# A change to a kernel

A Trainium2 kernel in raw Bass. Each change is traced through the code before it is run; then its result is given, and at the end why.

## The inputs

From the reference program:

~~~python
kernel_name = 'mk_flamingo_gated_d1_seqx_r4_f7a218'
~~~

The reference program's inputs, by name, type and shape:

~~~text
x: float32 [16, 112, 256]
ctx_1024: float32 [16, 375, 256]
mask_BxS2_bk0: bool [16, 375]
g_xattn: float32 [1]
g_ffn: float32 [1]
L0_xattn_ln_x_w: float32 [256]
L0_xattn_ln_x_b: float32 [256]
L0_xattn_ln_l_w: float32 [256]
L0_xattn_ln_l_b: float32 [256]
L0_xattn_Wq: float32 [256, 512]
L0_xattn_Wkv: float32 [256, 1024]
L0_xattn_q_scale: float32 [64]
L0_xattn_k_scale: float32 [64]
L0_xattn_Wo: float32 [512, 256]
L0_xattn_ln_o_w: float32 [256]
L0_xattn_ln_o_b: float32 [256]
L0_ffn_Wg: float32 [256, 8]
L0_ffn_W1: float32 [8, 256, 1024]
L0_ffn_b1: float32 [8, 1024]
L0_ffn_W2: float32 [8, 1024, 256]
L0_ffn_b2: float32 [8, 256]
~~~

## The kernel

This version passes the check below. Parts that the changes do not touch are left out, as marked.

~~~python
from contextlib import ExitStack
import concourse.bass as bass
from concourse import mybir
ALU = mybir.AluOpType
ACT = mybir.ActivationFunctionType
AX = mybir.AxisListType
F32 = mybir.dt.float32
F32R = mybir.dt.float32r
BF16 = mybir.dt.bfloat16
F16 = mybir.dt.float16
I32 = mybir.dt.int32
U32 = mybir.dt.uint32
U8 = mybir.dt.uint8
P = 128
# ... lines 15 to 22 left out
    def __init__(self, half, par, batches, steady=False):
        self.half, self.par, self.steady = half, par, steady
        self.s = s = 2 * half + par
        self.norm = steady or 0 <= s + 2 < batches
        self.project = steady or 0 <= s + 1 < batches
        self.heads = steady or 0 <= s < batches
        self.tail = steady or 0 <= s - 1 < batches
        self.gate = steady or 0 <= s - 2 < batches
    def at(self, k):
        return self.s + k, (self.par + k) % 2, self.half + (self.par + k) // 2
# ... lines 33 to 35 left out
):
    B, S, D = x.shape
    M = ctx_1024.shape[1]
    DH = q_scale.shape[0]
    INNER = Wq.shape[1]
    H = INNER // DH
    E, _, FF = W1.shape
    KD = D // P
    KI = INNER // P
# ... lines 45 to 47 left out
    KEYS = M + S
    KT = 4
    KR = (KEYS + KT - 1) // KT
    KP = KR * KT
# ... lines 52 to 55 left out
    TRIES = 3
    BITS = 16
# ... lines 58 to 75 stand in the diff
        return start + sum(len(t_present(Slot(s // 2, s % 2, B), bank)) for s in range(2, slot.s))
# ... lines 77 to 89 stand in the diff
            return
        eng.wait_ge(sem, count)
    def run_slots(eng, do):
        for slot in FIRST:
# ... lines 94 to 97 left out
        for slot in LAST:
            do(slot)
    with ExitStack() as stack:
        def sb(name, shape, dt=F32):
            return stack.enter_context(nc.sbuf_tensor(name, shape, dt))
        def ps(name, shape, dt=F32):
            return stack.enter_context(nc.psum_tensor(name, shape, dt))
        def sem(name):
            return stack.enter_context(nc.semaphore(name))
# ... lines 107 to 117 left out
        wg = sb("wg", [P, KD, E])
        gains = sb("gains", [P, 2])
        tanhs = sb("tanhs", [P, 2])
        qk = sb("qk", [P, 2])
# ... lines 122 to 128 stand in the diff
        carry = sb("carry", [S, P, 5], BF16)
        ids_i = sb("ids_i", [S, B * E], I32)
        tok_i = sb("tok_i", [S, B * E], I32)
# ... lines 132 to 135 left out
        wkv = sb("wkv", [P, 2, KD, 2 * INNER], F32R)
        wq = sb("wq", [P, 2, KD, INNER], F32R)
# ... lines 138 to 151 left out
        var_eps2 = sb("var_eps2", [P, 1])
        rstd2 = sb("rstd2", [P, 1])
# ... lines 154 to 165 stand in the diff
        qT = sb("qT", [P, 2, 2, KI, S], F32R)
        qT_low = sb("qT_low", [P, 2, KI, S], F32R)
        V = sb("V", [P, 2, KT, INNER])
        nm = sb("nm", [S, 2, KP])
# ... lines 170 to 176 left out
        oT = sb("oT", [P, 2, KI, S], F32R)
# ... lines 178 to 186 left out
        x2T = sb("x2T", [P, KD, S])
# ... lines 188 to 215 left out
        eqT = sb("eqT", [S, P], BF16)
        chosenT = sb("chosenT", [S, P], BF16)
# ... lines 218 to 223 stand in the diff
        idx = sb("idx", [S, 2, ST], I32)
        idx_y = sb("idx_y", [S, 2, ST], I32)
# ... lines 226 to 238 left out
        bankK = ps("bankK", [P, 512])
        bankV = ps("bankV", [P, 512])
# ... lines 241 to 245 left out
        small_in = sem("small_in")
# ... lines 247 to 249 left out
        x1_out = [sem("x1_out0"), sem("x1_out1")]
# ... lines 251 to 256 stand in the diff
        waited = sem("waited")
# ... lines 258 to 268 left out
        t_full, t_free = [sem("t_full0"), sem("t_full1")], [sem("t_free0"), sem("t_free1")]
        k_full, k_free = sem("k_full"), sem("k_free")
        kn_done = sem("kn_done")
        sq_done, ss_done, max_done, rn_done = sem("sq_done"), sem("ss_done"), sem("max_done"), sem("rn_done")
        v_full, v_free = sem("v_full"), sem("v_free")
        nm_done = sem("nm_done")
        s_full, neg_done, exp_done = sem("s_full"), sem("neg_done"), sem("exp_done")
        p_full, p_free = sem("p_full"), sem("p_free")
        pv_done = sem("pv_done")
# ... lines 278 to 299 left out
        w1_high, w1_low, w2_high, w2_low = sem("w1_high"), sem("w1_low"), sem("w2_high"), sem("w2_low")
# ... lines 301 to 307 stand in the diff
        wo_raw = raw2[:, KD * INNER:KD * INNER + KI * D].rearrange("p (k n) -> p k n", k=KI)
        SIDES = (slice(0, DH), slice(DH, P))
        def pieces(n, width, flat=False):
            if flat:
                return lambda bank: bank[:, 0:n * width]
            return lambda bank: bank[:, 0:n * width].rearrange("p (c k) -> p c k", c=n)
        def products(out, lhs, rhs, first, last):
            for n, (a, b) in enumerate(((0, 0), (0, 1), (1, 0))):
                mm = nc.tensor.matmul(out, lhs(a), rhs(b), start=first and n == 0, stop=last and n == 2)
            return mm
        @block.sync
        def _(sp):
            def load_raw(slot, k):
                b, par, n = slot.at(k)
                wait_for(sp, z0_done, b - 1)
                wait_for(sp, xn_done, b - 1)
                sp.dma_start(ctx_in[:, par, :, :], ctx_1024[b].rearrange("(p r) d -> p r d", r=R)).then_inc(raw_in[par], 16)
                sp.dma_start(x_in[:, par, :], x[b]).then_inc(raw_in[par], 16)
            def load_res(slot, k):
                b, par, n = slot.at(k)
                wait_for(sp, x1_done, b - 1)
                sp.dma_start(x_res[:, par, :], x[b]).then_inc(res_in[par], 16)
            for par in range(2):
                sp.sem_inc(x1_out[par], 16)
                sp.sem_inc(x2_out[par], 16)
            start = Slot(0, 0, B)
            load_raw(start, 0)
            for n, row in enumerate((ln_x_w, ln_x_b)):
                sp.dma_start(ctx_w[:, n, :], row.partition_broadcast(P)).then_inc(rows_in, 16)
            for n, row in enumerate((ln_l_w, ln_l_b)):
                sp.dma_start(lat_w[:, n, :], row.partition_broadcast(P)).then_inc(rows_in, 16)
            sp.dma_start(wkv_raw, Wkv.rearrange("(k p) n -> p k n", p=P)).then_inc(wkv_in, 16)
            load_raw(start, 1)
            sp.dma_start(wq_raw, Wq.rearrange("(k p) n -> p k n", p=P)).then_inc(wq_in, 16)
            for n, row in enumerate((ln_o_w, ln_o_b)):
                sp.dma_start(o_w[:, n, :], row.partition_broadcast(P)).then_inc(small_in, 16)
            for n, g in enumerate((g_xattn, g_ffn)):
                sp.dma_start(gains[:, n:n + 1], g.partition_broadcast(P)).then_inc(small_in, 16)
            for n, s_ in enumerate((q_scale, k_scale)):
                for half in range(P // DH):
                    sp.dma_start(qk[half * DH:(half + 1) * DH, n:n + 1], s_.rearrange("(p o) -> p o", o=1)).then_inc(qk_in, 16)
            sp.dma_start(mask8[:, :], mask.rearrange("b m -> (b m)").partition_broadcast(S)).then_inc(mask_in, 16)
# ... lines 350 to 356 stand in the diff
                    b, par, n = slot.at(-2)
                    wait_for(sp, x2_done, b + 1)
                    sp.dma_start(tokens.rearrange("(b t) d -> b t d", t=S)[b], x2[:, par, :]).then_inc(x2_out[par], 16)
                if slot.steady or 2 <= slot.s + 4 < B:
                    load_raw(slot, 4)
                if slot.tail:
                    b, par, n = slot.at(-1)
                    wait_for(sp, x1_done, b + 1)
                    sp.dma_start(out[b], x1[:, par, :]).then_inc(x1_out[par], 16)
# ... lines 366 to 369 left out
            sp.wait_ge(w_low, 3)
            sp.dma_start(raw1[:, :].rearrange("p (k n) -> p k n", k=KD), W1[0].rearrange("(k p) n -> p k n", p=P)).then_inc(w1_in, 16)
            sp.dma_start(raw2[:, :].rearrange("p (k n) -> p k n", k=KF), W2[0].rearrange("(k p) n -> p k n", p=P)).then_inc(w2_in, 16)
            with sp.Fori(LOOP[0], LOOP[1] - 1) as half:
                for par in range(2):
# ... lines 375 to 380 stand in the diff
                wait_for(sp, w2_low, e)
                sp.dma_start(raw2[:, :].rearrange("p (k n) -> p k n", k=KF), W2[e].rearrange("(k p) n -> p k n", p=P)).then_inc(w2_in, 16)
            with sp.Fori(1, E) as e:
                load_expert(e)
        @block.gpsimd
        def _(pool):
# ... lines 387 to 391 left out
            nc.gpsimd.iota(tok_i[:, :], [[0, B * E]], base=0, channel_multiplier=1).then_inc(iota_done, 1)
            pool.wait_ge(pool_set, 1)
            def do(slot):
# ... lines 395 to 409 left out
                def rnorms(m):
                    b, _, _ = slot.at(1)
                    rows = KR if m < KT else S
                    wait_for(pool, ss_done, 5 * b + m + 1)
                    settle(pool)
                    nc.gpsimd.tensor_scalar(ss_max[0:rows, m, :], ss[0:rows, m, :], L2_EPS ** 2, None, ALU.max).then_inc(max_done, 1)
                    wait_for(pool, max_done, 5 * b + m + 1)
                    nc.gpsimd.tensor_tensor(rnorm[0:rows, m, :], ss_max[0:rows, m, :], minus_half[0:rows, 0:H], ALU.pow).then_inc(rn_done, 1)
                def context_times():
# ... lines 419 to 427 stand in the diff
                    b, _, _ = slot.at(2)
                    wait_for(pool, zc_mul, b + 1)
                    b_row = ctx_w[0:CP, 1:2, :].to_broadcast([CP, R, D])
                    nc.gpsimd.tensor_tensor(z[0:CP, 0:R, :], z[0:CP, 0:R, :], b_row, ALU.add).then_inc(zc_done, 1)
                def latents_rstd():
                    b, _, _ = slot.at(2)
                    wait_for(pool, mv2_done, b + 1)
                    settle(pool)
                    nc.gpsimd.tensor_scalar(var_eps2[0:S, :], mean_var2[0:S, 1:2], LN_EPS, None, ALU.add).then_inc(eps2_done, 1)
                    wait_for(pool, eps2_done, b + 1)
                    nc.gpsimd.tensor_tensor(rstd2[0:S, :], var_eps2[0:S, :], minus_half[0:S, 0:1], ALU.pow).then_inc(rstd2_done, 1)
                def latents_affine():
                    b, _, _ = slot.at(2)
                    wait_for(pool, z0x_done, b + 1)
                    nc.gpsimd.tensor_tensor(z[0:S, R, :], z0[0:S, R, :], lat_w[0:S, 0, :], ALU.mult).then_inc(zl_mul, 1)
                    wait_for(pool, zl_mul, b + 1)
                    nc.gpsimd.tensor_tensor(z[0:S, R, :], z[0:S, R, :], lat_w[0:S, 1, :], ALU.add).then_inc(zl_done, 1)
                def output_rstd():
                    b, par, n = slot.at(-1)
                    wait_for(pool, wo_mv, b + 1)
                    settle(pool)
                    nc.gpsimd.tensor_scalar(ve_o[:, :], mv_o[:, 1:2], LN_EPS, None, ALU.add).then_inc(wo_eps, 1)
                    wait_for(pool, wo_eps, b + 1)
                    nc.gpsimd.tensor_tensor(rstd_o[:, :], ve_o[:, :], minus_half[0:S, 0:1], ALU.pow).then_inc(wo_rstd, 1)
                def residual():
# ... lines 453 to 458 left out
                    nc.gpsimd.tensor_tensor(x1[:, par, :], x1[:, par, :], o_w[0:S, 1, :], ALU.add).then_inc(yb_done, 1)
# ... lines 460 to 478 stand in the diff
                if slot.norm:
                    context_times()
                if slot.project:
# ... lines 482 to 497 stand in the diff
                wait_for(pool, ext_full, 2 * (e - 1))
# ... lines 499 to 564 left out
            for par in range(2):
                pool.wait_ge(y_out[par], 16 * ST * (E // 2))
        @block.scalar
        def _(act):
            act.wait_ge(wkv_in, 16)
            nc.scalar.activation(wkv[:, 0, :, :], wkv_raw, ACT.Copy).then_inc(w_high, 1)
            act.wait_ge(wq_in, 16)
            nc.scalar.activation(wq[:, 0, :, :], wq_raw, ACT.Copy).then_inc(w_high, 1)
            def small_products():
                act.wait_ge(small_in, 16 * N_SMALL)
                nc.scalar.activation(tanhs[:, :], gains[:, :], ACT.Tanh).then_inc(tanh_done, 1)
                act.wait_ge(wo_in, 16)
                nc.scalar.activation(wo[:, 0, :, :], wo_raw, ACT.Copy).then_inc(w_high, 1)
            def empty_t(slot, name, dst, cols):
                bank = t_bank_of(name)
                wait_for(act, t_full[bank], t_number(slot, name))
                nc.scalar.activation(dst, cols(bankT[bank]), ACT.Copy).then_inc(t_free[bank], 1)
            def high_t(slot, name, dst, cols, **kw):
                bank = t_bank_of(name)
                wait_for(act, t_full[bank], t_number(slot, name))
                nc.scalar.activation(dst, cols(bankT[bank]), ACT.Copy, **kw).then_inc(t_high, 1)
            def take_k(slot, m):
                b, _, _ = slot.at(1)
                rows = KR if m < KT else S
# ... lines 589 to 599 stand in the diff
                wait_for(act, t_full[t_bank_of(f"kT{t}")], t_number(slot, f"kT{t}"))
                for side, rows in enumerate(SIDES):
                    last = nc.scalar.activation(kT[rows, par, side, :, t * KR:(t + 1) * KR],
                                                pieces(KI, KR)(bankT[t_bank_of(f"kT{t}")])[rows], ACT.Copy)
                last.then_inc(t_high, 1)
            def empty_q(slot):
                b, par, _ = slot.at(1)
                wait_for(act, qk_done, 1)
                wait_for(act, t_full[t_bank_of("qT")], t_number(slot, "qT"))
                for side, rows in enumerate(SIDES):
                    last = nc.scalar.activation(qT[rows, par, side, :, :], pieces(KI, S)(bankT[t_bank_of("qT")])[rows],
                                                ACT.Copy, scale=qk_scale[rows, 0:1])
                last.then_inc(t_high, 1)
            def repeat_q(slot):
                b, par, _ = slot.at(1)
                wait_for(act, t_high, high_number(slot, "qT"))
                for side, rows in enumerate(SIDES):
                    last = nc.scalar.activation(qT[SIDES[1 - side], par, side, :, :],
                                                qT[rows, par, side, :, :].bitcast(F32), ACT.Copy)
                last.then_inc(q_twice, 1)
            def exp(slot, h):
                b, par, _ = slot.at(0)
                wait_for(act, neg_done, H * b + h + 1)
                wait_for(act, p_full, H * b + h - 1)
# ... lines 624 to 627 left out
            def empty_p(n, h):
                wait_for(act, p_full, n)
                wait_for(act, pv_done, n - 2)
                nc.scalar.activation(pT[0:KR, h % 2, :, :],
                                     bankP[0:KR, 0:KT * S].rearrange("p (t s) -> p t s", t=KT),
                                     ACT.Copy).then_inc(p_free, 1)
            def do(slot):
# ... lines 635 to 663 stand in the diff
                    if h == 0 and slot.tail:
                        empty_p(H * b, H - 1)
                    if h > 0 and slot.heads:
                        empty_p(H * b + h, h - 1)
# ... lines 668 to 688 stand in the diff
                act.wait_ge(t_free[bank], T_ALL[bank])
            nc.scalar.activation(sig[:, :], logits[:, :], ACT.Sigmoid).then_inc(sig_done, 1)
            def highs(e, par):
                wait_for(act, w1_in, 16 * (e + 1))
                wait_for(act, h_full, KF * (e - 1))
                nc.scalar.activation(w1[:, par, 0, :, :].rearrange("p k n -> p (k n)"), raw1[:, :], ACT.Copy).then_inc(w1_high, 1)
                wait_for(act, w2_in, 16 * (e + 1))
                wait_for(act, y_full, 2 * (e - 1))
                nc.scalar.activation(w2[:, par, 0, :, :].rearrange("p k n -> p (k n)"), raw2[:, :], ACT.Copy).then_inc(w2_high, 1)
            def high_ex(e):
                for kc in range(KD):
                    wait_for(act, ext_full, 2 * e + kc + 1)
                    nc.scalar.activation(exT[:, 0, kc, :], bankX[kc][:, 0:CAP], ACT.Copy).then_inc(ext_high, 1)
# ... lines 702 to 709 left out
            nc.scalar.activation(b1T[:, :], bankT[1][:, 0:E * KF], ACT.Copy).then_inc(b1_done, 1)
# ... lines 711 to 722 left out
        def _(dve):
            dve.wait_ge(iota_done, 1)
            nc.vector.tensor_scalar(ident[:, :], diff[:, :], float(P), None, ALU.is_equal)
# ... lines 726 to 732 stand in the diff
            n_steps = [1]
# ... lines 734 to 775 left out
            def norm_end(slot):
                b, _, _ = slot.at(2)
                wait_for(dve, rstd2_done, b + 1)
                wait_for(dve, zl_mul, b)
                nc.vector.tensor_scalar(z0[0:S, R, :], xn[:, :], mean_var2[0:S, 0:1], rstd2[0:S, :],
                                        ALU.subtract, ALU.mult).then_inc(z0x_done, 1)
            def sum_squares(slot, m):
                b, _, _ = slot.at(1)
                rows = KR if m < KT else S
                wait_for(dve, sq_done, 5 * b + m + 1)
                wait_for(dve, max_done, 5 * (b - 1) + m + 1)
                nc.vector.tensor_reduce(ss[0:rows, m, :], sq[0:rows, m % 2, :].rearrange("p (h d) -> p h d", h=H),
                                        AX.X, ALU.add).then_inc(ss_done, 1)
            def unit(slot, m):
# ... lines 790 to 796 stand in the diff
                        wait_for(dve, t_full[t_bank_of(f"kT{m - 2}")], t_number(slot, f"kT{m - 2}"))
                    dst = kn[0:rows, m % 2, :]
                else:
                    dst = qn[:, :]
                wait_for(dve, k_free, 5 * b + m + 1)
                nc.vector.tensor_tensor(dst.rearrange("p (h d) -> p h d", h=H), src, scale, ALU.mult).then_inc(kn_done, 1)
# ... lines 803 to 808 left out
            def negated(slot, h):
# ... lines 810 to 812 left out
                wait_for(dve, s_full, H * b + h + 1)
                wait_for(dve, exp_done, H * b + h - 1)
# ... lines 815 to 817 left out
            def divide(slot):
                b, par, _ = slot.at(-1)
                wait_for(dve, exp_done, H * (b + 1))
                nc.vector.reciprocal(rden[:, :], den[:, par, :]).then_inc(rden_done, 1)
                wait_for(dve, rden_done, b + 1)
                wait_for(dve, pv_done, H * (b + 1))
                if slot.s is not None and (slot.gate):
                    wait_for(dve, wo_full, b)
                nc.vector.tensor_tensor(on[:, :].rearrange("s (h d) -> s h d", h=H),
                                        bankO[0:S, 0:INNER].rearrange("s (h d) -> s h d", h=H),
                                        rden[:, :].unsqueeze(2).to_broadcast([S, H, DH]), ALU.mult).then_inc(on_done, 1)
            def out_stats(slot):
                b, _, _ = slot.at(-1)
                wait_for(dve, wo_full, b + 1)
                nc.vector.bn_stats(stat_o[:, :], bankV[0:S, 0:D]).then_inc(wo_stat, 1)
# ... lines 833 to 854 left out
            def low_t(slot, name, dst, cols, high):
                bank = t_bank_of(name)
# ... lines 857 to 863 stand in the diff
                bank = t_bank_of(f"kT{t}")
                wait_for(dve, t_high, high_number(slot, f"kT{t}"))
                for side, rows in enumerate(SIDES):
                    last = nc.vector.tensor_tensor(kT[SIDES[1 - side], par, side, :, cols], pieces(KI, KR)(bankT[bank])[rows],
                                                   kT[rows, par, side, :, cols].bitcast(F32), ALU.subtract)
                last.then_inc(t_free[bank], 1)
            def low_q(slot):
                b, par, _ = slot.at(1)
                bank = t_bank_of("qT")
                wait_for(dve, t_high, high_number(slot, "qT"))
                for side, rows in enumerate(SIDES):
                    last = nc.vector.scalar_tensor_tensor(
                        out=qT_low[rows, par, :, :], in0=pieces(KI, S)(bankT[bank])[rows], scalar=qk_scale[rows, 0:1],
                        in1=qT[rows, par, side, :, :].bitcast(F32), op0=ALU.mult, op1=ALU.subtract)
                last.then_inc(t_free[bank], 1)
            def low_o(slot):
                low_t(slot, "oT", oT[:, 1, :, :], pieces(KI, S), oT[:, 0, :, :])
            def low_weights(n, parts, raw):
                dve.wait_ge(w_high, n + 1)
                nc.vector.tensor_tensor(parts[:, 1, :, :], raw, parts[:, 0, :, :].bitcast(F32), ALU.subtract).then_inc(w_low, 1)
            def small_products():
                dve.wait_ge(tanh_done, 1)
                dve.wait_ge(small_in, 16 * N_SMALL)
                nc.vector.tensor_scalar(o_w[:, :, :], o_w[:, :, :], tanhs[:, 0:1], None, ALU.mult).then_inc(const_done, 1)
                dve.wait_ge(w_high, 3)
                nc.vector.tensor_tensor(wo[:, 1, :, :], wo_raw, wo[:, 0, :, :].bitcast(F32), ALU.subtract).then_inc(w_low, 1)
            def do(slot):
                if not slot.steady and slot.s == -1:
# ... lines 892 to 957 stand in the diff
            nc.vector.tensor_scalar(tied[:, :], logits[:, :], SIGMOID_ONE, 0.0, ALU.min, ALU.add).then_inc(tied_done, 1)
# ... lines 959 to 1057 left out
            def results(e, par, n):
# ... lines 1059 to 1061 left out
                for half in range(2):
                    wait_for(dve, y_full, 2 * e + half + 1)
                    nc.vector.tensor_tensor(y_b[:, 2 * half:2 * half + 2, :],
                                            bankY[half][0:S, 0:2 * D].rearrange("s (t d) -> s t d", t=2),
                                            b2_all[:, bass.ds(e, 1), :].to_broadcast([S, 2, D]), ALU.add).then_inc(y_free, 1)
# ... lines 1067 to 1071 left out
            def expert(e, par, n, more=2):
# ... lines 1073 to 1077 left out
                results(e, par, n)
                if more > 1:
# ... lines 1080 to 1085 stand in the diff
            for par in range(2):
                expert(par, par, 0)
            with dve.Fori(1, E // 2 - 1) as n:
# ... lines 1089 to 1094 left out
        def _(pe):
            pe.wait_ge(const_done, 1)
            def t_bank(slot, name):
                bank = t_bank_of(name)
                wait_for(pe, t_free[bank], t_number(slot, name) - 1)
                return bankT[bank], t_full[bank]
# ... lines 1101 to 1107 stand in the diff
                for r in range(R):
                    nc.tensor.transpose(bank[:, r * CP:(r + 1) * CP], z[0:CP, r, kc * P:(kc + 1) * P], ident[0:CP, 0:CP])
# ... lines 1110 to 1121 stand in the diff
                b, _, _ = slot.at(1)
# ... lines 1123 to 1129 stand in the diff
                b, _, _ = slot.at(1)
                if t != 2 or not slot.tail:
                    wait_for(pe, v_free, KT * b + t)
# ... lines 1133 to 1139 stand in the diff
                b, _, _ = slot.at(1)
                wait_for(pe, kn_done, 5 * b + t + 1)
                bank, full = t_bank(slot, f"kT{t}")
                for c in range(KI):
                    last = nc.tensor.transpose(bank[:, c * KR:(c + 1) * KR], kn[0:KR, t % 2, c * P:(c + 1) * P],
                                               ident[0:KR, 0:KR])
                last.then_inc(full, 1)
            def transpose_q(slot):
                b, _, _ = slot.at(1)
                wait_for(pe, kn_done, 5 * b + KT + 1)
                bank, full = t_bank(slot, "qT")
                for c in range(KI):
                    last = nc.tensor.transpose(bank[:, c * S:(c + 1) * S], qn[:, c * P:(c + 1) * P], ident[0:S, 0:S])
                last.then_inc(full, 1)
# ... lines 1154 to 1161 stand in the diff
                nc.tensor.matmul(bankS[0:S, h % 2, 0:KP], qT[:, par, side, h // 2, :], kT[:, par, side, h // 2, :],
                                 start=True, stop=False)
                nc.tensor.matmul(bankS[0:S, h % 2, 0:KP], qT_low[rows, par, h // 2, :], kT[rows, par, side, h // 2, :],
# ... lines 1165 to 1172 left out
            def attend(n, b, par, h):
                wait_for(pe, p_free, n)
                if h == 0:
                    wait_for(pe, on_done, b)
                    wait_for(pe, v_free, KT * (b + 1))
# ... lines 1178 to 1180 left out
                last.then_inc(pv_done, 1)
# ... lines 1182 to 1188 left out
            def project_out(slot):
# ... lines 1190 to 1192 left out
                if slot.project:
                    wait_for(pe, v_free, KT * (b + 2) + 2)
                else:
                    wait_for(pe, v_free, KT * B)
# ... lines 1197 to 1208 left out
            def gate_logits(slot):
                wait_for(pe, small_in, 16 * N_SMALL)
                t_taken(slot, "x2T")
                bank, full = t_bank(slot, "gate")
                for kc in range(KD):
                    last = nc.tensor.matmul(bank[0:S, 0:E], x2T[:, kc, :], wg[:, kc, :], start=(kc == 0), stop=(kc == KD - 1))
                last.then_inc(full, 1)
            def do(slot):
                for h in range(H):
# ... lines 1218 to 1242 stand in the diff
                    if h > 0 and slot.heads:
                        transpose_p(H * b + h, h - 1)
                    if h < 2 and slot.tail:
                        b1_, par1, _ = slot.at(-1)
                        attend(H * b - 1 + h, b1_, par1, H - 2 + h)
                    if h >= 2 and slot.heads:
                        attend(H * b + h - 1, b, par, h - 2)
# ... lines 1250 to 1270 stand in the diff
            run_slots(pe, do)
            pe.wait_ge(tied_done, 1)
# ... lines 1273 to 1288 left out
            nc.tensor.transpose(bankT[1][:, 0:E * KF], b1_rows[:, :], ident[0:E * KF, 0:E * KF]).then_inc(b1_full, 1)
            def find(e, par):
                wait_for(pe, carry_done, e + 1)
                wait_for(pe, gate_sum, 2 * e)
                for b in range(B):
                    if b % HOT == 0:
                        wait_for(pe, hot_done, e * (B // HOT) + b // HOT + 1)
# ... lines 1296 to 1317 left out
            def expert_out(e, par, n):
                wait_for(pe, w2_low, e + 1)
                for half in range(2):
                    wait_for(pe, y_free, 2 * (e - 1) + half + 1)
                    for t in range(2):
                        rows = (2 * half + t) * S
# ... lines 1324 to 1369 left out
~~~

## The check

Each version is built for the chip and then run in the instruction-level simulator with its race detector on. The run must end, and the outputs must be finite and agree with the reference within bounds. A version can fail by a data race, a semaphore race, a deadlock, NaN or inf, wrong values, a read of memory that it has not written, or a refusal by the build. The simulator fills memory that was never written with NaN and refuses most reads of bytes that still belong to an earlier tile.

## Change 1, to the kernel above

~~~diff
--- before.py
+++ after.py
@@ -58,18 +58,19 @@
     assert CP * R == M and ST * S == CAP and B * E == P and KEYS < 512
     tokens = nc.dram_tensor("tokens_scratch", [TOK, D], F32).ap()
     out_rows = out.rearrange("b t d -> (b t) d")
-    T_ORDER = ("xT0", "xT1", "x2T", "oT", "kT0", "gate", "kT1", "kT2", "kT3", "qT")
+    T_ORDER = ("kT0", "oT", "kT1", "kT2", "x2T", "kT3", "xT0", "gate", "qT", "xT1")
     def t_bank_of(name):
         return T_ORDER.index(name) % 2
     def t_present(slot, bank):
         return [n for n in T_ORDER[bank::2]
-                if (slot.tail if n == "oT" else slot.gate if n in ("x2T", "gate") else slot.project)]
+                if (slot.tail if n == "oT" else slot.gate if n in ("x2T", "gate")
+                    else slot.norm if n in ("xT0", "xT1") else slot.project)]
     FIRST = [Slot(-1, 0, B), Slot(-1, 1, B), Slot(0, 0, B), Slot(0, 1, B)]
     LOOP = (1, B // 2 - 1)
     LAST = [Slot(B // 2 - 1, 0, B), Slot(B // 2 - 1, 1, B), Slot(B // 2, 0, B), Slot(B // 2, 1, B)]
     def t_before(slot, bank):
         start = sum(len(t_present(s, bank)) for s in FIRST)
-        if slot.steady or 2 <= slot.s <= B - 1:
+        if slot.steady or 2 <= slot.s <= B - 2:
             return start + (slot.s - 2) * (len(T_ORDER) // 2)
         if slot.s < 2:
             return sum(len(t_present(s, bank)) for s in FIRST if s.s < slot.s)
@@ -77,13 +78,14 @@
     def t_number(slot, name):
         bank = t_bank_of(name)
         return t_before(slot, bank) + t_present(slot, bank).index(name) + 1
+    def highs_present(slot):
+        return [n for n in T_ORDER if n not in ("x2T", "gate") and n in t_present(slot, t_bank_of(n))]
     def high_number(slot, name):
-        names = [n for n in T_ORDER if n not in ("x2T", "gate") and n in t_present(slot, t_bank_of(n))]
-        if slot.steady or 1 <= slot.s <= B - 1:
-            before = 14 + (slot.s - 1) * 8
+        if slot.steady or 2 <= slot.s <= B - 2:
+            before = sum(len(highs_present(s)) for s in FIRST) + (slot.s - 2) * 8
         else:
-            before = 7 * (slot.s + 1) if slot.s < 1 else 14 + (B - 2) * 8 + (slot.s - B + 1)
-        return before + names.index(name) + 1
+            before = sum(len(highs_present(Slot(s // 2, s % 2, B))) for s in range(-2, slot.s))
+        return before + highs_present(slot).index(name) + 1
     T_ALL = [t_before(Slot(B // 2 + 1, 0, B), bank) for bank in range(2)]
     def wait_for(eng, sem, count):
         if isinstance(count, int) and count <= 0:
@@ -122,7 +124,6 @@
         qk_scale = sb("qk_scale", [P, 1])
         b1_rows = sb("b1_rows", [E * KF, P])
         b1T = sb("b1T", [P, E * KF])
-        b2_all = sb("b2_all", [S, E, D])
         logits = sb("logits", [S, B * E])
         x1 = sb("x1", [S, 2, D])
         x2 = sb("x2", [S, 2, D])
@@ -154,12 +155,12 @@
         z0 = sb("z0", [P, 4, D])
         xn = sb("xn", [S, D])
         z = sb("z", [P, 4, D])
-        xT = sb("xT", [P, 2, KD, KP], F32R)
+        xT = sb("xT", [P, 2, 2, KD, KP], F32R)
         sq = sb("sq", [P, 2, INNER])
         ss = sb("ss", [P, 5, H])
         ss_max = sb("ss_max", [P, 5, H])
         rnorm = sb("rnorm", [P, 5, H])
-        kraw = sb("kraw", [P, 3, INNER])
+        kraw = sb("kraw", [P, 2, INNER])
         kn = sb("kn", [P, 2, INNER])
         qn = sb("qn", [S, INNER])
         kT = sb("kT", [P, 2, 2, KI, KP], F32R)
@@ -218,6 +219,7 @@
         place = sb("place", [S, P])
         sig = sb("sig", [S, P])
         rest = sb("rest", [S, P])
+        b2_all = sb("b2_all", [S, E, D])
         onehot = sb("onehot", [S, B, CAP], BF16)
         carry_e = sb("carry_e", [S, 2, B, 5], BF16)
         idx_f = sb("idx_f", [S, ST])
@@ -251,6 +253,7 @@
         x2_out = [sem("x2_out0"), sem("x2_out1")]
         w1_in, w2_in = sem("w1_in"), sem("w2_in")
         rows_in = sem("rows_in")
+        b2_in = sem("b2_in")
         ex_in = [sem("ex_in0"), sem("ex_in1")]
         y_out = [sem("y_out0"), sem("y_out1")]
         iota_done = sem("iota_done")
@@ -301,7 +304,7 @@
         carry_done = sem("carry_done")
         y_full, y_free, y_done = sem("y_full"), sem("y_free"), sem("y_done")
         v_exp, gate_sum = sem("v_exp"), sem("gate_sum")
-        N_SMALL = 7
+        N_SMALL = 6
         block = stack.enter_context(nc.Block())
         wkv_raw = raw1[:, :].rearrange("p (k n) -> p k n", k=KD)
         wq_raw = raw2[:, 0:KD * INNER].rearrange("p (k n) -> p k n", k=KD)
@@ -350,7 +353,6 @@
             sp.dma_start(wo_raw, Wo.rearrange("(k p) n -> p k n", p=P)).then_inc(wo_in, 16)
             sp.dma_start(wg[:, :, :], Wg.rearrange("(k p) n -> p k n", p=P)).then_inc(small_in, 16)
             sp.dma_start(b1_rows[:, :], b1.rearrange("e (k p) -> (e k) p", p=P)).then_inc(small_in, 16)
-            sp.dma_start(b2_all[:, :, :], b2.partition_broadcast(S)).then_inc(small_in, 16)
             sp.dma_start(x_res[:, 0, :], x[0]).then_inc(res_in[0], 16)
             def do(slot):
                 if slot.gate:
@@ -375,6 +377,9 @@
                     do(Slot(half, par, B, steady=True))
             for slot in [Slot(B // 2 - 2, 0, B), Slot(B // 2 - 2, 1, B)] + LAST:
                 do(slot)
+            for bank in range(2):
+                sp.wait_ge(t_free[bank], T_ALL[bank])
+            sp.dma_start(b2_all[:, :, :], b2.partition_broadcast(S)).then_inc(b2_in, 16)
             def load_expert(e):
                 wait_for(sp, w1_low, e)
                 sp.dma_start(raw1[:, :].rearrange("p (k n) -> p k n", k=KD), W1[e].rearrange("(k p) n -> p k n", p=P)).then_inc(w1_in, 16)
@@ -419,9 +424,8 @@
                     b, _, _ = slot.at(2)
                     wait_for(pool, rows_in, 16 * 4)
                     wait_for(pool, z0_done, b + 1)
-                    if slot.project:
-                        for kc in range(KD):
-                            wait_for(pool, t_full[t_bank_of(f"xT{kc}")], t_number(slot, f"xT{kc}"))
+                    for bank in range(2):
+                        wait_for(pool, t_full[bank], t_before(slot, bank))
                     w_row = ctx_w[0:CP, 0:1, :].to_broadcast([CP, R, D])
                     nc.gpsimd.tensor_tensor(z[0:CP, 0:R, :], z0[0:CP, 0:R, :], w_row, ALU.mult).then_inc(zc_mul, 1)
                 def context_plus():
@@ -460,19 +464,6 @@
                     wait_for(pool, yb_done, b + 1)
                     wait_for(pool, res_in[par], 16 * (n + 1))
                     nc.gpsimd.tensor_tensor(x1[:, par, :], x1[:, par, :], x_res[:, par, :], ALU.add).then_inc(x1_done, 1)
-                if not slot.tail:
-                    if slot.project:
-                        for m in range(KT + 1):
-                            rnorms(m)
-                    if slot.norm:
-                        if not slot.project:
-                            latents_rstd()
-                        context_times()
-                        context_plus()
-                        if slot.project:
-                            latents_rstd()
-                        latents_affine()
-                    return
                 if slot.project:
                     rnorms(0)
                     rnorms(1)
@@ -482,16 +473,16 @@
                     rnorms(2)
                 if slot.norm:
                     context_plus()
+                    latents_rstd()
                 if slot.project:
                     rnorms(3)
                 if slot.norm:
-                    latents_rstd()
-                output_rstd()
+                    latents_affine()
                 if slot.project:
                     rnorms(4)
-                if slot.norm:
-                    latents_affine()
-                residual()
+                if slot.tail:
+                    output_rstd()
+                    residual()
             run_slots(pool, do)
             def gather(e, par, n):
                 wait_for(pool, idx_done, e + 1)
@@ -589,11 +580,13 @@
                 wait_for(act, k_full, 5 * b + m + 1)
                 wait_for(act, ss_done, 5 * b + (m - 1 if m else 0))
                 nc.scalar.activation(sq[0:rows, m % 2, :], bankK[0:rows, 0:INNER], ACT.Square).then_inc(sq_done, 1)
-                wait_for(act, kn_done, 5 * b + (m - 2 if m < 2 else m - 1 if m < KT else 0))
-                nc.scalar.activation(kraw[0:rows, m % 2 if m < KT else 2, :], bankK[0:rows, 0:INNER], ACT.Copy).then_inc(k_free, 1)
+                wait_for(act, kn_done, 5 * b + (m - 1 if m >= 2 else -m))
+                nc.scalar.activation(kraw[0:rows, m % 2, :], bankK[0:rows, 0:INNER], ACT.Copy).then_inc(k_free, 1)
             def empty_v(slot, t):
                 b, par, _ = slot.at(1)
                 wait_for(act, v_full, KT * b + t + 1)
+                if t == 0:
+                    wait_for(act, pv_done, H * (b - 1))
                 nc.scalar.activation(V[0:KR, par, t, :], bankV[0:KR, 0:INNER], ACT.Copy).then_inc(v_free, 1)
             def empty_k(slot, t):
                 b, par, _ = slot.at(1)
@@ -635,29 +628,16 @@
                 for h in range(H):
                     if not slot.steady and slot.s == -1 and h == 1:
                         small_products()
-                    if h == 0 and slot.project:
-                        high_t(slot, "xT0", xT[:, 0, 0, 0:KEYS], pieces(1, KEYS, flat=True))
-                    if h == 3 and slot.gate:
+                    if h == 5 and slot.gate:
                         empty_t(slot, "x2T", x2T[:, :, :], pieces(KD, S))
-                    if slot.project:
-                        if h == 5:
-                            empty_k(slot, 2)
-                        if h == 6:
-                            empty_k(slot, 3)
-                        if h == 7:
-                            empty_q(slot)
+                    if h >= H - KD and slot.norm:
+                        kc = h - (H - KD)
+                        high_t(slot, f"xT{kc}", xT[:, slot.par, 0, kc, 0:KEYS], pieces(1, KEYS, flat=True))
                     if slot.heads:
                         exp(slot, h)
-                    if slot.project:
-                        if h == 2:
-                            take_k(slot, 1)
-                        if h == 3:
-                            take_k(slot, 2)
-                        if h == 4:
-                            take_k(slot, 3)
-                        if h == 5:
-                            take_k(slot, 4)
-                    if h == 4 and slot.gate:
+                    if slot.project and h < KT + 1:
+                        take_k(slot, h)
+                    if h == 6 and slot.gate:
                         b, _, _ = slot.at(-2)
                         empty_t(slot, "gate", logits[:, bass.ds(b * E, E)], lambda bank: bank[0:S, 0:E])
                     b, _, _ = slot.at(0)
@@ -668,21 +648,15 @@
                     if h == 3 and slot.tail:
                         high_t(slot, "oT", oT[:, 0, :, :], pieces(KI, S))
                     if slot.project:
-                        if h == 0:
-                            high_t(slot, "xT1", xT[:, 0, 1, 0:KEYS], pieces(1, KEYS, flat=True))
-                        if h == 1:
-                            take_k(slot, 0)
-                            empty_v(slot, 0)
-                        if h == 2:
-                            empty_v(slot, 1)
-                        if h == 3:
-                            empty_k(slot, 0)
-                        if h == 4:
-                            empty_k(slot, 1)
+                        if 2 <= h < 2 + KT:
+                            empty_k(slot, h - 2)
+                        if 1 <= h < 3:
+                            empty_v(slot, h - 1)
                         if h == 6:
+                            empty_q(slot)
+                            repeat_q(slot)
                             empty_v(slot, 2)
                         if h == 7:
-                            repeat_q(slot)
                             empty_v(slot, 3)
             run_slots(act, do)
             for bank in range(2):
@@ -726,7 +700,7 @@
             nc.vector.tensor_scalar(same[:, :], diff[:, :], E - 1, None, ALU.bitwise_and).then_inc(v_step, 1)
             nc.vector.memset(nm[:, :, M:KEYS], 0.0)
             nc.vector.memset(nm[:, :, KEYS:KP], MASKED)
-            nc.vector.memset(xT[:, :, :, KEYS:KP].bitcast(F32), 0.0)
+            nc.vector.memset(xT[:, :, :, :, KEYS:KP].bitcast(F32), 0.0)
             nc.vector.memset(ones_b[:, :], 1.0)
             nc.vector.tensor_scalar(upto[:, :], diff[:, :], float(P), None, ALU.is_ge)
             nc.vector.tensor_scalar(before_e[:, :], diff[:, :], float(P), None, ALU.is_gt).then_inc(const_done, 1)
@@ -790,7 +764,7 @@
                 b, _, _ = slot.at(1)
                 rows = KR if m < KT else S
                 wait_for(dve, rn_done, 5 * b + m + 1)
-                src = kraw[0:rows, m % 2 if m < KT else 2, :].rearrange("p (h d) -> p h d", h=H)
+                src = kraw[0:rows, m % 2, :].rearrange("p (h d) -> p h d", h=H)
                 scale = rnorm[0:rows, m, :].unsqueeze(2).to_broadcast([rows, H, DH])
                 if m < KT:
                     if m >= 2:
@@ -857,7 +831,8 @@
                 wait_for(dve, t_high, high_number(slot, name))
                 nc.vector.tensor_tensor(dst, cols(bankT[bank]), high.bitcast(F32), ALU.subtract).then_inc(t_free[bank], 1)
             def low_x(slot, kc):
-                low_t(slot, f"xT{kc}", xT[:, 1, kc, 0:KEYS], pieces(1, KEYS, flat=True), xT[:, 0, kc, 0:KEYS])
+                low_t(slot, f"xT{kc}", xT[:, slot.par, 1, kc, 0:KEYS], pieces(1, KEYS, flat=True),
+                      xT[:, slot.par, 0, kc, 0:KEYS])
             def low_k(slot, t):
                 b, par, _ = slot.at(1)
                 cols = slice(t * KR, (t + 1) * KR)
@@ -892,66 +867,75 @@
                     dve.wait_ge(qk_in, 16 * 4)
                     nc.vector.tensor_scalar(qk_scale[:, :], qk[:, 0:1], qk[:, 1:2], -SCALE, ALU.mult, ALU.mult).then_inc(qk_done, 1)
                 for h in range(H):
-                    if not slot.steady and slot.s == -1 and h == 1:
-                        small_products()
-                    if not slot.steady and slot.s == -2 and h == 4:
-                        low_weights(0, wkv, wkv_raw)
-                    if not slot.steady and slot.s == -2 and h == 7:
-                        low_weights(1, wq, wq_raw)
+                    if not slot.steady:
+                        if slot.s == -2 and h == 5:
+                            low_weights(0, wkv, wkv_raw)
+                        if slot.s == -1 and h == 1:
+                            small_products()
+                        if slot.s == -1 and h == 2:
+                            low_weights(1, wq, wq_raw)
                     if slot.heads:
                         negated(slot, h)
-                    if h == 0 and slot.project:
-                        low_x(slot, 0)
-                        low_x(slot, 1)
-                    if h == 1:
+                    if h == 0:
                         if slot.gate:
                             gate_stats(slot)
                         if slot.norm:
                             norm_begin(slot)
+                        if slot.project:
+                            sum_squares(slot, 0)
+                    if h == 1:
                         if slot.tail:
                             divide(slot)
                         if slot.project:
-                            sum_squares(slot, 0)
-                    if h == 2:
+                            sum_squares(slot, 1)
                         if slot.gate:
                             gate_norm(slot)
                         if slot.project:
-                            sum_squares(slot, 1)
                             unit(slot, 0)
+                    if h == 2:
+                        if slot.project:
+                            sum_squares(slot, 2)
                         if slot.norm:
                             norm_rows(slot)
+                        if slot.project:
+                            unit(slot, 1)
                     if h == 3:
                         if slot.project:
-                            unit(slot, 1)
-                            sum_squares(slot, 2)
+                            low_k(slot, 0)
+                            sum_squares(slot, 3)
                         if slot.tail:
                             low_o(slot)
-                        if slot.project:
-                            low_k(slot, 0)
                         if slot.norm:
                             norm_again(slot)
-                    if h == 4 and slot.project:
-                        sum_squares(slot, 3)
-                        unit(slot, 2)
-                        low_k(slot, 1)
+                        if slot.project:
+                            unit(slot, 2)
+                    if h == 4:
+                        if slot.project:
+                            low_k(slot, 1)
+                            sum_squares(slot, 4)
+                            unit(slot, 3)
+                        if slot.norm:
+                            norm_end(slot)
                     if h == 5:
+                        if slot.project:
+                            low_k(slot, 2)
                         if slot.tail:
                             out_stats(slot)
                         if slot.project:
-                            low_k(slot, 2)
-                            unit(slot, 3)
-                            sum_squares(slot, 4)
                             mask_row(slot)
+                            unit(slot, 4)
+                    if h == 6:
+                        if slot.project:
+                            low_k(slot, 3)
                         if slot.tail:
                             out_norm(slot)
-                    if h == 6:
+                        if slot.norm:
+                            low_x(slot, 0)
+                    if h == 7:
                         if slot.project:
-                            unit(slot, 4)
-                            low_k(slot, 3)
+                            low_q(slot)
                         if slot.norm:
-                            norm_end(slot)
-                    if h == 7 and slot.project:
-                        low_q(slot)
+                            low_x(slot, 1)
             run_slots(dve, do)
             for bank in range(2):
                 dve.wait_ge(t_free[bank], T_ALL[bank])
@@ -1080,6 +1064,7 @@
                     ids(e + 2, par, n + 1)
             hot(0, 0)
             ids(0, 0, 0)
+            dve.wait_ge(b2_in, 16)
             hot(1, 1)
             ids(1, 1, 0)
             lows_ex(0)
@@ -1101,7 +1086,7 @@
             def t_taken(slot, name):
                 wait_for(pe, t_free[t_bank_of(name)], t_number(slot, name))
             def transpose_x(slot, kc):
-                b, _, _ = slot.at(1)
+                b, _, _ = slot.at(2)
                 wait_for(pe, zc_done, b + 1)
                 wait_for(pe, zl_done, b + 1)
                 bank, full = t_bank(slot, f"xT{kc}")
@@ -1110,12 +1095,13 @@
                 nc.tensor.transpose(bank[:, M:KEYS], z[0:S, R, kc * P:(kc + 1) * P], ident[0:S, 0:S]).then_inc(full, 1)
             def keys(slot, t):
                 b, _, _ = slot.at(1)
-                for kc in range(KD):
-                    t_taken(slot, f"xT{kc}")
+                if t == 0:
+                    for bank in range(2):
+                        wait_for(pe, t_free[bank], t_before(slot, bank))
                 wait_for(pe, w_low, 1)
                 wait_for(pe, k_free, 5 * b + t)
                 for kc in range(KD):
-                    last = products(bankK[0:KR, 0:INNER], lambda a: xT[:, a, kc, t * KR:(t + 1) * KR],
+                    last = products(bankK[0:KR, 0:INNER], lambda a: xT[:, 1 - slot.par, a, kc, t * KR:(t + 1) * KR],
                                     lambda a: wkv[:, a, kc, 0:INNER], kc == 0, kc == KD - 1)
                 last.then_inc(k_full, 1)
             def queries(slot):
@@ -1123,7 +1109,7 @@
                 wait_for(pe, w_low, 2)
                 wait_for(pe, k_free, 5 * b + KT)
                 for kc in range(KD):
-                    last = products(bankK[0:S, 0:INNER], lambda a: xT[:, a, kc, M:KEYS], lambda a: wq[:, a, kc, :],
+                    last = products(bankK[0:S, 0:INNER], lambda a: xT[:, 1 - slot.par, a, kc, M:KEYS], lambda a: wq[:, a, kc, :],
                                     kc == 0, kc == KD - 1)
                 last.then_inc(k_full, 1)
             def values(slot, t):
@@ -1133,7 +1119,7 @@
                 else:
                     wait_for(pe, wo_free, b - 1)
                 for kc in range(KD):
-                    last = products(bankV[0:KR, 0:INNER], lambda a: xT[:, a, kc, t * KR:(t + 1) * KR],
+                    last = products(bankV[0:KR, 0:INNER], lambda a: xT[:, 1 - slot.par, a, kc, t * KR:(t + 1) * KR],
                                     lambda a: wkv[:, a, kc, INNER:], kc == 0, kc == KD - 1)
                 last.then_inc(v_full, 1)
             def transpose_k(slot, t):
@@ -1154,8 +1140,9 @@
             def scores(slot, h):
                 b, par, _ = slot.at(0)
                 if h == 0:
-                    for bank in range(2):
-                        wait_for(pe, t_free[bank], t_before(slot, bank))
+                    wait_for(pe, t_free[t_bank_of("qT")], t_before(slot, t_bank_of("qT")))
+                    xT1 = 1 if slot.steady or slot.s + 1 < B else 0
+                    wait_for(pe, t_free[t_bank_of("xT1")], t_before(slot, t_bank_of("xT1")) - xT1)
                     wait_for(pe, q_twice, b + 1)
                 wait_for(pe, neg_done, H * b + h - 1)
                 side, rows = h % 2, SIDES[h % 2]
@@ -1218,25 +1205,16 @@
                     b, par, _ = slot.at(0)
                     if slot.heads:
                         scores(slot, h)
-                    if slot.project and h == 0:
-                        transpose_x(slot, 0)
-                    if h == 3 and slot.gate:
+                    if h == 5 and slot.gate:
                         transpose_x2(slot)
+                    if h >= H - KD and slot.norm:
+                        transpose_x(slot, h - (H - KD))
                     if slot.project:
-                        if h == 2:
-                            keys(slot, 1)
-                        if h == 3:
-                            keys(slot, 2)
-                        if h == 4:
-                            keys(slot, 3)
-                        if h == 5:
-                            transpose_k(slot, 2)
+                        if h < KT:
+                            keys(slot, h)
+                        if h == KT:
                             queries(slot)
-                        if h == 6:
-                            transpose_k(slot, 3)
-                        if h == 7:
-                            transpose_q(slot)
-                    if h == 4 and slot.gate:
+                    if h == 6 and slot.gate:
                         gate_logits(slot)
                     if h == 0 and slot.tail:
                         transpose_p(H * b, H - 1)
@@ -1250,21 +1228,15 @@
                     if h == 3 and slot.tail:
                         transpose_o(slot)
                     if slot.project:
-                        if h == 0:
-                            transpose_x(slot, 1)
-                        if h == 1:
-                            keys(slot, 0)
-                            values(slot, 0)
-                        if h == 2:
-                            values(slot, 1)
-                        if h == 3:
-                            transpose_k(slot, 0)
-                        if h == 4:
-                            transpose_k(slot, 1)
+                        if 2 <= h < 2 + KT:
+                            transpose_k(slot, h - 2)
+                        if 1 <= h < 3:
+                            values(slot, h - 1)
                     if h == 4 and slot.tail:
                         project_out(slot)
                     if slot.project:
                         if h == 6:
+                            transpose_q(slot)
                             values(slot, 2)
                         if h == 7:
                             values(slot, 3)
~~~

### Trace

1. The hunks, in order.
- T_ORDER reordered. Even places (bank 0): kT0, kT1, x2T, xT0, qT. Odd places (bank 1): oT, kT2, kT3, gate, xT1. xT0/xT1 belong to `slot.norm`. `t_before` counts fully only to B-2.
- `high_number` rebuilt from `highs_present`.
- b2_all is declared later; xT gains a parity dimension; kraw goes from 3 rows to 2.
- New semaphore b2_in; N_SMALL 7 to 6; the b2 DMA moves behind the slots.
- Pool: z guard, merged order. ACT: kraw and sq waits, a pv_done wait in `empty_v`, new order. DVE: weight order, new order, b2_in wait. PE: `transpose_x` a slot earlier, waits in `keys` and `scores`, new order.

2. Do transpose numbers match PE issue order? Steady PE: kT0 at h=2, oT then kT1 at 3, kT2 at 4, x2T then kT3 at 5, xT0, gate, qT at 6, xT1 at 7 (`h >= H - KD`, KD=2, H=8). Bank 0 gets kT0, kT1, x2T, xT0, qT; bank 1 gets oT, kT2, kT3, gate, xT1. Both match, five per slot.

3. Does ACT's t_high order match? ACT: kT0 (2), oT, kT1 (3), kT2 (4), kT3 (5), xT0 (6, ahead of exp), qT (6), xT1 (7). This is T_ORDER without x2T and gate: 8 per full slot.

4. Edge counts. Norm fails first at s=B-2, so slots 2..B-3 are full, and `start + (s-2)*5` is right up to s=B-2. Beyond that the sum over `range(2, slot.s)` takes over. Slot -2 holds xT0 and xT1; slot -1 lacks oT, x2T and gate; `Slot(s//2, s%2, B)` gives (-1,0) and (-1,1) there. T_ALL sums to s=B+1.

5. t_free has two incrementers, ACT (x2T, gate) and DVE. Can one wait be met by either? `t_bank` holds each transpose until `t_number - 1`, so a bank has one unreleased tenant at a time. That also keeps PE off a bank under read, which matters because the Trainium skill's PSUM page makes a same-bank, same-quadrant access by two engines an error.

6. xT parity. Slot s writes `xT[:, slot.par, ...]` for batch s+2; slot s+1 reads `1 - slot.par`, the same row, for its batch (s+1)+1. RAW: `keys` at t=0 waits `t_before(slot, bank)` on both banks, which covers the previous slot's low_x(0) and low_x(1); each follows t_high. Queries and values come later on PE. WAR: row par was last read by slot s-1's values(3). ACT's write waits t_full from a transpose issued after it, and the skill's TensorE page has matmuls complete in program order.

7. `scores` at h=0 needs kT and qT_low from slot s-1. Bank 0 full covers kT0, kT1 and qT. Bank 1 less one covers kT2 and kT3, since only xT1 is last. The subtraction is 1 when s+1<B, exactly when slot s-1 had norm: at s=B-2 it is 1, at s=B-1 it is 0. q_twice covers the repeated half.

8. kraw with two rows. Waits on kn_done: m=0 5b, m=1 5b-1, m=2 5b+1, m=3 5b+2, m=4 5b+3. Row 0 previously held m=4 of b-1 (5b), then m=0 (5b+1), then m=2 (5b+3). Row 1 held m=3 of b-1 (5b-1), then m=1 (5b+2). All exact; `unit` uses the same m % 2.

9. Weight order. Is `wait_for(pe, w_low, 2)` in `queries` still about wq? DVE now issues low_weights(0) at s=-2, small_products (wo) at s=-1 h=1, low_weights(1) at h=2. So w_low=2 means wo is done, not wq. Does anything else order wq's low half before queries reads it? `queries` also waits k_free 4, which take_k(3) posts only after `kn_done` 2, meaning unit(1). unit(1) sits at the end of DVE h=2, after low_weights(1). VectorE is a strict FIFO by the skill's PSUM page, so the chain DVE to ACT to PE orders it. The count is misleading, the data is not. All w_low increments come from DVE in order; keys needs only 1, and SP's raw reload needs 3.

10. V. Batch s+1 overwrites batch s-1's row, whose heads 6 and 7 are attended in slot s at h=0 and 1. `pv_done >= H*(b-1)` = H*s is reached by the h=1 attend, which precedes values(0) on PE. For s=-1 and 0 the count is not positive and is skipped.

11. Deadlock walk, steady slot.
- h=0: keys(0) waits low_x(1) of DVE h=7 before; take_k(0); sum_squares(0).
- h=1: DVE `divide` waits the h=1 attend; PE needs take_k(0), exp(0) and empty_p at ACT h=0, none of them behind divide. unit(0) waits rnorms(0), the first of Pool's rnorms.
- h=2: take_k(2) waits unit(0); transpose_k(0) likewise. Pool's context_times waits z work at DVE h=2, before which DVE needs rnorms(0); unit(1) needs rnorms(1), ahead of context_times.
- h=3: take_k(3) waits unit(1); low_o waits ACT's oT, behind take_k(3); norm_again feeds latents_rstd; unit(2) needs rnorms(2), earlier on Pool.
- h=4: unit(3) needs rnorms(3), after latents_rstd, fed at h=3. norm_end then frees latents_affine, and rnorms(4) precedes unit(4) at h=5.
- h=5: x2T needs low_k(1) (DVE h=4); out_stats needs project_out (PE h=4).
- h=6: transpose_x(0) needs latents_affine and x2T's release; gate needs low_k(3), before out_norm; transpose_q needs low_x(0), after out_norm, which needs Pool's output_rstd. values(2) needs wo_free from out_norm.
- h=7: transpose_x(1) needs gate's release at ACT h=6.
No cycle appears.

12. Startup. At s=-1 DVE h=1 waits w_high 3 and tanh_done from ACT h=1, which is behind take_k(0) only; keys(0) needs w_low 1 from s=-2 h=5. Progress holds.

13. z guard. context_times waits t_full at `t_before` on both banks, so the last slot's xT transposes have finished reading z. In slot -2 the count is 0.

14. b2. The small_in DMAs now number 2+2+1+1=6, matching N_SMALL. SP waits T_ALL on both t_free; the last gate release lies downstream of residual and attention. One DMA posts 16 to b2_in, and DVE waits 16 before the first `expert`, where `results` reads b2_all. Whether b2_all shares phase-one bytes lies in unprinted lines.

15. Operands. The xT memset has free dimensions 2, 2, KD and the pad: four, within the 4-D layout of the skill's SBUF page, and the outer three have uniform stride. Space: xT grows 16·KP bytes, at most 8 KiB; kraw loses INNER·4 and b2_all leaves the early list; the total cannot be formed.

16. Weighing. No certain fault was found. The riskiest new access is queries' read of wq's low half, closed by `wait_for(act, kn_done, 5 * b + (m - 1 if m >= 2 else -m))` feeding k_free. Residual risk is in hidden norm and gate waits, b2_all's placement and space. The forecast is that it passes.

Verdict before the run: it passes the check (chance of passing: 82 in 100).

### Result

The version passed the check.

## Why change 1 passed

A near version failed with a data race:

~~~text
RaceCondition: Single-core race (core 0)
WRITE(V) without proper synchronization with prior op READ(V) which is PE instruction #275, but this WRITE is only synchronized with PE instructions through #262.
Prior Instruction I-4374 :  PE Matmult wait:S[p_free]>=8 out=[dt.float32@bankO_set+448:[[512, 112], [1, 64]]] in=[dt.float32@V_set+448:[[4096, 122], [1, 64]], dt.float32@pT_set+448:[[896, 122], [1, 112]]] start_tensor_calc=True stop_tensor_calc=False tile_size=(128, 128) tile_position=(0, 0) 
[cut]
~~~

From that version to this one:

~~~diff
--- before.py
+++ after.py
@@ -586,4 +586,6 @@
                 b, par, _ = slot.at(1)
                 wait_for(act, v_full, KT * b + t + 1)
+                if t == 0:
+                    wait_for(act, pv_done, H * (b - 1))
                 nc.scalar.activation(V[0:KR, par, t, :], bankV[0:KR, 0:INNER], ACT.Copy).then_inc(v_free, 1)
             def empty_k(slot, t):
@@ -647,8 +649,8 @@
                         high_t(slot, "oT", oT[:, 0, :, :], pieces(KI, S))
                     if slot.project:
-                        if h < 2:
-                            empty_v(slot, h)
                         if 2 <= h < 2 + KT:
                             empty_k(slot, h - 2)
+                        if 1 <= h < 3:
+                            empty_v(slot, h - 1)
                         if h == 6:
                             empty_q(slot)
@@ -1227,8 +1229,8 @@
                         transpose_o(slot)
                     if slot.project:
-                        if h < 2:
-                            values(slot, h)
                         if 2 <= h < 2 + KT:
                             transpose_k(slot, h - 2)
+                        if 1 <= h < 3:
+                            values(slot, h - 1)
                     if h == 4 and slot.tail:
                         project_out(slot)
~~~

The tightest place is the reuse of a `V` row. In slot s, `empty_v(slot, 0)` writes batch s+1 over batch s-1, whose heads 6 and 7 are attended in that slot at h=0 and h=1.

The near version issued `values(slot, h)` and `empty_v(slot, h)` at `h < 2`. `values(0)` then preceded the h=1 `attend` on PE, so `v_full` vouched for nothing after it. The message fits: the reader waits `S[p_free]>=8` and starts at `V_set+448`, which is head 7 (7·64) of batch 0, attended in slot 1. The write was ordered only through #262, before #275. The writer is not printed; likely it is the `empty_v` of batch 2.

Two edits close this. Under `1 <= h < 3`, `values(0)` follows the h=1 `attend`, so `v_full` covers that read. `wait_for(act, pv_done, H * (b - 1))` also asks for 8 at b=2, all of batch 0's heads. Either alone was not run; by the code the move suffices. The kernel before the change had `values(slot, 0)` at h=1 too, protected by the same order.

The rule is from the code and the skill's TensorE page: matmuls complete in program order, so a semaphore covers only what was issued up to it.

On a chip. No chip run of this version is shown, and a pass in the simulator leaves that open.

The trace in hindsight. Step 10 decided it: it named the reused row, heads 6 and 7, the count H·s, and the h=1 `attend` ahead of `values(0)`. Step 1 is false in "kraw and sq waits": only the `kn_done` wait before the `kraw` copy changed, and the `ss_done` wait before `sq` is context. Step 16 ranked the `wq` low half as riskiest; its chain through `kn_done` holds by the code. Steps 11 and 14 rested partly on left-out lines, among them the bodies of `out_norm` and of the norm functions other than `norm_end`, and the placement of `b2_all`. The pass settles space and `b2_all`'s placement for the check, and that no deadlock occurred there.

To carry over. When a producing matmul is moved within a slot whose double-buffered row is still being read, check that the last reader of the old contents is issued before that producer, or that the overwriting engine waits on the reader's own count.
